# A change to a kernel

A Trainium2 kernel in raw Bass. Each change is traced through the code before it is run; then its result is given, and at the end why.

## The inputs

The reference program's inputs, by name, type and shape:

~~~text
L0_attn_x: float32 [8, 512, 128]
L0_attn_W_q: float32 [128, 128]
L0_attn_b_q: float32 [128]
L0_attn_W_k: float32 [128, 128]
L0_attn_b_k: float32 [128]
L0_attn_W_v: float32 [128, 128]
L0_attn_b_v: float32 [128]
L0_attn_W_o: float32 [128, 128]
L0_attn_b_o: float32 [128]
L0_attn_rel_k_table: float32 [5, 8]
L0_attn_rel_v_table: float32 [5, 8]
L0_ffn_Wqkv: float32 [6, 128, 3072]
L0_ffn_q_scale: float32 [6, 64]
L0_ffn_k_scale: float32 [6, 64]
L0_ffn_Wo: float32 [6, 1024, 128]
L0_ffn_ln_g: float32 [6, 128]
L0_ffn_ln_b: float32 [6, 128]
L0_ffn_W1: float32 [6, 128, 682]
L0_ffn_b1: float32 [6, 682]
L0_ffn_W2: float32 [6, 341, 128]
L0_ffn_b2: float32 [6, 128]
~~~

## The kernel

This version passes the check below. Parts that the changes do not touch are left out, as marked.

~~~python
from contextlib import ExitStack
import numpy as np
import concourse.bass as bass
from concourse import mybir
from concourse.alu_op_type import AluOpType as ALU
F32 = mybir.dt.float32
F32R = mybir.dt.float32r
BF16 = mybir.dt.bfloat16
I32 = mybir.dt.int32
ACT = mybir.ActivationFunctionType
X = mybir.AxisListType.X
P = 128
B, N, D = 8, 512, 128
TPS = N // P
H = 16
HA = D // H
HB = 64
INNER = H * HB
W = 32
NW = P // W
PAIRS = H // 2
# ... lines 22 to 27 left out
HB1 = HB + 1
# ... lines 29 to 31 left out
C_MQ = C_ROPE + 4 * TPS * HB
C_MQ0 = C_MQ + 2 * W
C_FAR = C_MQ0 + 2 * W
C_FART = C_FAR + P
C_SEL = C_FART + P
# ... lines 37 to 41 left out
def constants():
    c = np.zeros((P, NCONST), np.float32)
    c[:, C_ID:C_ID + P] = np.eye(P, dtype=np.float32)
    half = np.arange(0, HB, 2, dtype=np.float32)
    inv_freq = (np.float32(1.0) / np.float32(10000.0) ** (half / np.float32(HB))).astype(np.float32)
    t = np.arange(N, dtype=np.float32)
    freqs = (t[:, None] * inv_freq[None, :]).astype(np.float32)
    base = ((half + np.float32(0.4 * HB)) / np.float32(1.4 * HB)).astype(np.float32)
    power = ((t - N // 2) / np.float32(W // 2)).astype(np.float32)
# ... lines 51 to 57 left out
    rope = np.stack(tables).astype(np.float32).reshape(4, TPS, P, HB).transpose(2, 0, 1, 3)
    c[:, C_ROPE:C_MQ] = rope.reshape(P, -1)
    r, k2 = np.arange(P)[:, None] % W, np.arange(2 * W)[None, :]
    shut = np.where((k2 < r) | (k2 > r + W), MASKED, 0.0)
    c[:, C_MQ:C_MQ + 2 * W] = shut
    first = (np.arange(P)[:, None] % (2 * W) < W) & (k2 < W)
    c[:, C_MQ0:C_MQ0 + 2 * W] = np.where(first, MASKED, shut)
    far = np.where(np.arange(P)[None, :] >= np.arange(P)[:, None], MASKED, 0.0)
    c[:, C_FAR:C_FAR + P] = far
    row, query = np.arange(P)[:, None] % (2 * W), np.arange(P)[None, :]
    c[:, C_SEL:C_SEL + P] = np.where(query < W, query == row, query % W + W == row)
# ... lines 69 to 78 left out
def bc(ap, where, n):
    ap = ap.unsqueeze(where)
    return ap.broadcast_to([n if i == where else m for i, m in enumerate(ap.shape)])
def rsqrt_steps(eng, sem, count, y, x, half_x, tmp, steps=3):
# ... lines 83 to 113 left out
def rsqrt_beside(eng, sem, count, y, x, seeds, tmp, steps=3):
# ... lines 115 to 128 left out
for name, columns in (("w_pad", 2 * H * 4 * HA), ("w_all", 3 * D), ("wo", D), ("bias", 4 * D), ("rel", 2 * 3 * HA),
                      ("b_pad", 2 * (H // 4)), ("r_pad", 1)):
    end = max((place.stop for place in PARAMS.values()), default=0)
    PARAMS[name] = slice(end, end + columns)
NPARAMS = PARAMS["r_pad"].stop
def parameters(Wq, bq, Wk, bk, Wv, bv, Wo, bo, rel_k, rel_v):
    G = 4
# ... lines 136 to 142 left out
    rows = [np.broadcast_to(b.reshape(H // G, G, 1, HA), (H // G, G, 4, HA)).reshape(H // G, P).T for b in (bq, bk)]
    p[:, PARAMS["b_pad"]] = np.concatenate(rows, 1)
    p[:, PARAMS["r_pad"]] = np.tile(rel_k[0], P // HA)[:, None]
    return p
def relative_attention(nc, x, const, params, state, total, rank):
    with ExitStack() as ctx:
        sb = lambda n, s, d=F32: ctx.enter_context(nc.sbuf_tensor(n, s, d))
        sem = lambda n: ctx.enter_context(nc.semaphore(n))
        G = 4
# ... lines 152 to 167 left out
        par = sb("a_par", [P, NPARAMS])
        w_pad = par[:, PARAMS["w_pad"]].rearrange("p (i h r d) -> p i h r d", i=2, h=H, r=4)
        w_all, wo = par[:, PARAMS["w_all"]], par[:, PARAMS["wo"]]
        bias = par[:, PARAMS["bias"]].rearrange("p (i d) -> p i d", i=4)
        rel = par[:, PARAMS["rel"]].rearrange("p (i r d) -> p i r d", i=2, r=3)
        b_pad = par[:, PARAMS["b_pad"]].rearrange("p (i n) -> p i n", i=2)
        r_pad = par[:, PARAMS["r_pad"]]
# ... lines 175 to 224 left out
        slots, m_turns, last = {}, {}, [(0, 0)] * 3
        def has_slot(name, operations):
            k = len(slots) % 3
            fills, used = last[k]
            slots[name] = (k, fills + 1, used, used + operations)
            last[k] = (fills + 1, used + operations)
# ... lines 231 to 249 left out
        for y in range(GROUPS):
            s, p = divmod(y, NG)
            for j in range(PIECES):
                naturals_take(y + 1, j)
                has_slot(("turn", y, j), 1)
# ... lines 255 to 272 left out
        def bank(name, a=None):
# ... lines 274 to 301 left out
        def _(sp):
            for s in range(B):
                sp.dma_start(normed[:, s, :, :], x[s].rearrange("(t p) d -> p t d", p=P)).then_inc(x_in[s], 16)
                if s == 0:
                    sp.dma_start(par[:], params).then_inc(par_in, 16)
# ... lines 307 to 312 left out
        def _(pool):
# ... lines 314 to 316 left out
            def join_queries(y):
                wait_used(pool, ("proj", y, 0))
                if y >= NG:
                    wait_used(pool, ("turn", y - NG, PIECES - 1))
                pool.tensor_tensor(qT[:, y % NG, :], high[:, 0, :].bitcast(F32), lowT[:, 0, :], ALU.add).then_inc(joined, 1)
            def join_keys(y):
                wait_used(pool, ("proj", y, 1))
                for r in range(G):
                    rows = slice(32 * r, 32 * (r + 1))
                    pool.wait_ge(joined, JOINS * y + 1 + r)
                    pool.tensor_tensor(kT[rows, y % NG, r, 1:N], high[rows, 1, 0:N - 1].bitcast(F32), lowT[rows, 1, 0:N - 1],
                                       ALU.add).then_inc(joined, 1)
                pool.wait_ge(joined, JOINS * (y + 1))
            def add_bias(s):
                pool.wait_ge(xo_in, 16 * s + 16)
                pool.tensor_tensor(xo[:], xo[:], bc(bias[:, 3, :], 1, TPS), ALU.add).then_inc(xo_made, 1)
# ... lines 333 to 340 left out
            def near_values(s):
# ... lines 342 to 344 left out
                for i in range(2):
                    pool.tensor_tensor(per_tile_head(pv_near[:, i, :, :]), per_tile_head(near[:, s % 2, :, 2 + 2 * i, :]),
                                       bc(p01[:, i, :, :], 3, HA), ALU.mult).then_inc(pool_chain, 1)
# ... lines 348 to 359 left out
            for n, (i, r) in enumerate(((0, 2), (1, 2), (0, 1), (1, 1))):
                pool.tensor_tensor(per_head(near_bias[:, 1 + n, :]), per_head(bias[:, 1 + i, :]),
                                   bc(rel[:, i, r, :], 1, H), ALU.add).then_inc(bias_made, 1)
            pool.wait_ge(bias_made, 5)
            pool.tensor_tensor(per_head(far_v_bias), per_head(far_v_bias), bc(rel[:, 1, 0, :], 1, H),
# ... lines 365 to 367 left out
            pool.tensor_tensor(b_low[:], b_pad[:], bc(part[:, 0:2], 2, NG), ALU.mult).then_inc(bias_made, 1)
            pool.wait_ge(bias_made, 8)
            pool.tensor_tensor(b_low[:], b_low[:], bc(rank["const"][:, C_ONE:C_ONE + 2], 2, NG), ALU.add).then_inc(bias_made, 1)
            pool.tensor_tensor(b_pad[:], b_pad[:], bc(part[:, 2:4], 2, NG), ALU.mult).then_inc(bias_made, 1)
# ... lines 372 to 394 left out
        def _(pe):
# ... lines 396 to 401 left out
            def project(y, i):
                s, g = divmod(y, NG)
                me = ("proj", y, i)
                wait_slot(pe, me)
                if g == 0:
                    wait_m_used(pe, ("x", s))
                pe.matmul(bank(me, 0), w_pad[:, i, G * g:G * (g + 1), :, :].rearrange("p h r d -> p (h r d)"),
                          xT[:, 1:N + 1], start=True, stop=True).then_inc(filled(me), 1)
# ... lines 410 to 416 left out
            def shut(target, mask):
                pe.matmul(target, rank["id_bf"][:], bc(mask, 1, target.shape[1]) if len(target.shape) == 3 else mask,
                          start=True, stop=False, skip_group_check=True)
            def score(target, left, right):
                return pe.matmul(target, left, right, start=False, stop=True, skip_group_check=True)
# ... lines 422 to 447 left out
            def turned(y, j):
                me = ("turn", y, j)
# ... lines 450 to 469 left out
            def values(y, kt):
                s, g = divmod(y, NG)
                for j in ((0, 1), (2, 3), (4,), ())[kt]:
                    wait_used(pe, ("turn", y, j))
# ... lines 474 to 480 left out
                for r in range(G):
                    done = pe.matmul(O[32 * r:32 * (r + 1), P * kt:N], va[:, s % 2, kt, G * g + r, :], probs[:, r, at:at + n],
                                     start=(kt == 0), stop=(kt == 2), skip_group_check=True)
# ... lines 484 to 491 left out
            def turn_sums(s, i):
# ... lines 493 to 497 left out
                for g in range(NG):
                    at = 144 * (i % 2) + 36 * g
                    done = pe.matmul(bank(me, i // 2)[:, at:at + 36], sumsT[:, g, P * TILES[i]:P * (TILES[i] + 1)], keep,
                                     start=True, stop=True, skip_group_check=True)
# ... lines 502 to 517 left out
            for i in range(2):
                project(0, i)
# ... lines 520 to 522 left out
            for y in (1, 2):
                for i in range(2):
                    project(y, i)
# ... lines 526 to 530 left out
            for y in range(GROUPS):
                s, p = divmod(y, NG)
                for j in range(PIECES):
# ... lines 534 to 547 left out
                    if j == 2 and y + 3 < GROUPS:
                        project(y + 3, 0)
# ... lines 550 to 555 left out
                if y + 3 < GROUPS:
                    project(y + 3, 1)
# ... lines 558 to 567 left out
        def _(act):
# ... lines 569 to 583 left out
            def weights(y, j):
                me = ("turn", y, j)
# ... lines 586 to 634 left out
        def _(dve):
# ... lines 636 to 647 left out
            def maximum(y, j):
                me = ("nat", y, j)
                wait_filled(dve, me)
                pair = maxima[:, y % 2, 2 * (j % 2):2 * (j % 2) + 2, :]
                if j < 2:
                    target, source = pair[:, :, 4], bank(me)
                elif j < 4:
                    target, source = pair[:, :, 0:4], bank(me).rearrange("p a (t c) -> p a t c", t=TPS)
                else:
                    target, source = maxima[:, y % 2, :, 5], bank(me).rearrange("p a (h c) -> p (a h) c", h=2)
                dve.tensor_reduce(target, source, X, ALU.max).then_inc(used(me), 1)
            def near_scores(s):
                for i in range(2):
                    dve.wait_ge(prods, 2 * s + i + 1)
                    dve.tensor_reduce(s01[:, i, :, :], per_tile_head(prod[:, i, :, :]), X, ALU.add).then_inc(s01_ready, 1)
# ... lines 663 to 668 left out
            def negate_maxima(y):
                s, g = divmod(y, NG)
                heads = slice(G * g, G * (g + 1))
                for j in range(PIECES):
                    wait_used(dve, ("nat", y, j))
                dve.tensor_reduce(maxima[:, y % 2, :, 6], maxima[:, y % 2, :, 0:3], X, ALU.max).then_inc(top_ready, 1)
# ... lines 675 to 686 left out
            def less_maxima(y):
                wait_m_filled(dve, ("neg", y))
                if y >= 2:
                    wait_used(dve, ("turn", y - 2, PIECES - 1))
                dve.tensor_tensor(qm[:, y % 2, :], qT[:, y % NG, :].bitcast(F32), M[:], ALU.add).then_inc(m_used, 1)
            def normalize(s):
# ... lines 693 to 698 left out
                halves = lambda v: v.rearrange("p (a t) h -> p a (t h)", a=2)
                dve.tensor_tensor(halves(den[:]), o[:, :, :, HA], halves(p_sum[:]), ALU.add).then_inc(used(me), 1)
# ... lines 701 to 706 left out
                dve.tensor_tensor(per_tile_head(on[:]), per_tile_head(on[:]), bc(rden[:], 3, HA), ALU.mult).then_inc(fin, 1)
# ... lines 708 to 711 left out
            def norm(first, last, chained):
                for i in range(first, last):
# ... lines 714 to 716 left out
                dve.wait_ge(stats_made, last)
                for i in range(first, last):
                    dve.bn_aggr(mv[:, i, :], stats[:, i, :]).then_inc(mv_made, 1)
                dve.wait_ge(mv_made, last)
                now = slice(first, last)
# ... lines 722 to 725 left out
                for i in range(first, last):
                    dve.tensor_scalar(tiles[:, i, :], tiles[:, i, :], mv[:, i, 0:1], rstd[:, i:i + 1],
                                      ALU.subtract, ALU.mult).then_inc(norm_made, 1)
# ... lines 729 to 733 left out
            for r in range(G):
                rows = slice(32 * r, 32 * (r + 1))
                dve.tensor_copy(kT[rows, :, r, 0], rank["const"][rows, C_SHUT:C_SHUT + 1].broadcast_to([32, NG])).then_inc(filled_in, 1)
# ... lines 737 to 766 left out
def windowed_layers(nc, Wqkv, qs, ks, Wout, ln_g, ln_b, W1, b1, W2, b2, state, total, rank, out):
    with ExitStack() as ctx:
        sb = lambda n, s, d=F32: ctx.enter_context(nc.sbuf_tensor(n, s, d))
        sem = lambda n: ctx.enter_context(nc.semaphore(n))
        VALUES = 3
        w_hi, w_lo = sb("w_hi", [P, 3 * INNER], F32R), sb("w_lo", [P, 3 * INNER], F32R)
        w_out = sb("w_out", [P, PAIRS, D])
        qk_scale = sb("qk_scale", [P, 4, HB])
        rope = sb("rope", [P, 4, TPS, HB])
# ... lines 776 to 790 left out
        qT = sb("qT", [P, PAIRS, P])
        kT = sb("kT", [P, 2, PAIRS, W + P])
        va = sb("va", [P, VALUES, 2, PAIRS, HB1])
        vs = sb("vs", [P, 2, 3, PAIRS, HB1])
        m = sb("m", [P, 2, PAIRS])
        shared = sb("shared", [P, 3, INNER])
        e = shared[:, 0, :].rearrange("p (j r k) -> p j r k", j=PAIRS, r=2)
        pw = shared[:, 1, :].rearrange("p (j r k) -> p j r k", j=PAIRS, r=2)
        pT = shared[:, 2, :].rearrange("p (j q) -> p j q", j=PAIRS)
        hT = shared[:].rearrange("p a (b n) -> p (a b) n", b=2).rearrange("p (a j) n -> p a j n", a=2)
        rden = sb("rden", [P, 2, PAIRS])
        on = sb("on", [P, PAIRS, 2, HB])
        oT = sb("oT", [P, PAIRS, P])
        credit = sb("credit", [P, 48])
        zeros = sb("zeros", [P, PAIRS, W])
# ... lines 806 to 812 left out
        PS = ctx.enter_context(nc.psum_tensor("PS", [P, 8, 512], F32))
        ident = rank["const"][:, C_ID:C_ID + P]
        mask_bf, mean_w = rank["mask_bf"], rank["mean_w"]
        sel_bf = mask_bf[:, C_SEL - C_MQ:C_SEL - C_MQ + P]
        mask_q = {t: mask_bf[:, 2 * W * (t == 0):2 * W * (t == 0) + 2 * W] for t in range(TPS)}
# ... lines 818 to 822 left out
        VS_IN = 16 * 8
        THIRDS = (2, 1, 0)
        def placed(par, w):
            return ((0, None, 1, 2), (0, 1, 2, None))[par][w]
# ... lines 827 to 829 left out
        vs_in = [sem("vs_in0"), sem("vs_in1")]
        out_done = sem("out_done")
        hi_made, lo_made, rope_made = sem("hi_made"), sem("lo_made"), sem("rope_made")
        hi1_made, lo1_made = sem("hi1_made"), sem("lo1_made")
        xh_made, xl_made = sem("xh_made"), sem("xl_made")
        q_mm, k_mm, v_mm = sem("q_mm"), sem("k_mm"), sem("v_mm")
        sqq_made, sqk_made = sem("sqq_made"), sem("sqk_made")
        rq_made, rk_made = sem("rq_made"), sem("rk_made")
        ss_made = sem("ss_made")
        half_made, ln_made, seed_made, rn_more = sem("half_made"), sem("ln_made"), sem("seed_made"), sem("rn_more")
        addq_made, addk_made = sem("addq_made"), sem("addk_made")
        qn_made, kn_made = sem("qn_made"), sem("kn_made")
        carried = sem("carried")
# ... lines 843 to 849 stand in the diff
        pt_mm, pT_made = sem("pt_mm"), sem("pT_made")
        pv_begun, s_begun, carry_begun = sem("pv_begun"), sem("s_begun"), sem("carry_begun")
        pv_mm = sem("pv_mm")
        rden_made, on_made = sem("rden_made"), sem("on_made")
        ot_mm = sem("ot_mm")
        oT_made = sem("oT_made")
        y_mm = sem("y_mm")
        attn_done = sem("attn_done")
        fsf_made, mean_mm, cen_made = sem("fsf_made"), sem("mean_mm"), sem("cen_made")
        sqf_made, var_mm, f_chain, rb_mm = sem("sqf_made"), sem("var_mm"), sem("f_chain"), sem("rb_mm")
        xn_made, fh_made, fl_made = sem("xn_made"), sem("fh_made"), sem("fl_made")
        g_mm, a_mm = sem("g_mm"), sem("a_mm")
        gel_made, h_made = sem("gel_made"), sem("h_made")
# ... lines 863 to 874 left out
        def at(T, back, n, i):
            return n * (T - back + CREDIT) + i
# ... lines 877 to 879 left out
            if t == 0:
                return s, 1
            if t == 2 and not (isinstance(s, int) and s == B - 1):
                return s + 1, 0
            return None
        def half_source(s, half, rows):
            first = N // 2 * half + (1 if rows.start == 0 else 0)
            return state[rows, bass.ds(s, 1), first:first + N // 2].rearrange("p a n -> p (a n)")
        def halves(lay, s, half):
            return 2 * (lay * B + s) + half
        def half_free(eng, lay, s, half):
            eng.wait_ge(v_mm, 2 * (lay * (B * TPS) + s * TPS + 2 * half - 2 + CREDIT))
        def number(lay, s, t):
# ... lines 893 to 898 stand in the diff
            eng.wait_ge(xh_made, 2 * halves(lay, s, half) + 2)
            cols = slice(N // 2 * half, N // 2 * (half + 1))
            for n, rows in enumerate((slice(0, 64), slice(64, P))):
                if n:
                    eng.wait_ge(xl_made, 2 * halves(lay, s, half) + 1)
                eng.tensor_tensor(xl[rows, cols], half_source(s, half, rows), xh[rows, cols].bitcast(F32),
                                  ALU.subtract).then_inc(xl_made, 1)
        def third(i):
            return slice(INNER * i, INNER * (i + 1))
        def last_projected(eng, lay):
            eng.wait_ge(v_mm, 2 * (lay * (B * TPS) + CREDIT))
        def feed_forward(eng, step):
            for i in range(B // 2):
                step(i, i + 1 if i + 1 < B // 2 else None)
        @block.sync
        def _(sp):
            def load_out(lay):
                sp.dma_start(w_out[:], Wout[bass.ds(lay, 1), :, :].rearrange("a (j p) d -> p (a j) d", p=P)).then_inc(wout_in, 16)
            def load_attention(lay):
# ... lines 918 to 920 left out
                for i, v in enumerate((qs, ks)):
                    v = v[bass.ds(lay, 1), :]
                    wide = v.broadcast_to([P, HB])
# ... lines 924 to 939 left out
            def layer(lay, prefetch):
                def slot(lay, s, t, ages):
                    T = number(lay, s, t)
                    sm, tm = before(s, t)
                    if 1 in ages:
                        sp.wait_ge(v_made, at(T, 1, 2, 2))
                        sp.wait_ge(pv_mm, at(T, 3, 2, 2))
                        now, here, last = tm % 2, room(s, t, 1), room(s, t, 2)
                        for par in range(2):
                            r = 2 * W * par
                            for to, tile, row, n in [(r, last, P - W, W)] + [(r + W, here, 0, W)]:
                                sp.dma_start(vs[to:to + n, now, 0, :, :], va[row:row + n, tile, par, :, :]).then_inc(vs_in[now], 16)
                            for w in range(1, NW):
                                k = placed(par, w)
                                if k is not None:
                                    sp.dma_start(vs[r:r + 2 * W, now, k, :, :],
                                                 va[W * (w - 1):W * (w + 1), here, par, :, :]).then_inc(vs_in[now], 16)
# ... lines 957 to 960 left out
                sp.wait_ge(qt_mm, 2 * (lay * (B * TPS) + B * TPS + CREDIT))
# ... lines 962 to 977 left out
        def _(pool):
# ... lines 979 to 986 left out
            def scale_rope(lay):
                pool.wait_ge(scale_in, 96 * lay + 96)
                pool.wait_ge(rk_made, 2 * (lay * (B * TPS) + CREDIT))
                pool.wait_ge(rq_made, 2 * (lay * (B * TPS) + CREDIT))
                for i in range(4):
                    pool.tensor_tensor(rope[:, i, :, :],
                                       rank["const"][:, C_ROPE + i * TPS * HB:C_ROPE + (i + 1) * TPS * HB].rearrange("p (t d) -> p t d", t=TPS),
                                       bc(qk_scale[:, i, :], 1, TPS), ALU.mult).then_inc(rope_made, 1)
            def rope_and_scale(lay, s, t):
# ... lines 996 to 1000 left out
                def scale(i, added, done):
                    pool.wait_ge(added, at(T, 0, 1, 1))
                    h = mine[:, i, :].rearrange("p (h d) -> p h d", h=H)
                    pool.tensor_tensor(h, h, bc(rn[:, H * i:H * (i + 1)], 2, HB), ALU.mult).then_inc(done, 1)
                add(1, rk_made, addk_made)
                add(0, rq_made, addq_made)
# ... lines 1007 to 1009 left out
                scale(0, addq_made, qn_made)
                scale(1, addk_made, kn_made)
                new = next_half(s, t)
                if new is not None:
                    pool.wait_ge(kn_made, at(T, 0, 1, 1))
                    split_rest(pool, lay, *new)
                    pool.wait_ge(xl_made, 2 * halves(lay, *new) + 2)
            def layer(lay, follows):
# ... lines 1018 to 1021 left out
                def slot(lay, s, t, ages):
                    T = number(lay, s, t)
                    if 1 in ages:
                        pool.wait_ge(kT_made, at(T, 2, 2, 2))
                        pool.wait_ge(s_mm, at(T, 3, 1, 1))
                        pool.sem_inc(carry_begun, 1)
                        pool.tensor_copy(kT[:, 1 - t % 2, :, 0:W], kT[:, t % 2, :, P:P + W]).then_inc(carried, 1)
                    if list(ages) == CLOSING:
                        norm(0)
                    if 0 in ages:
                        rope_and_scale(lay, s, t)
                    if (s, t) == (2, 3):
                        pool.wait_ge(hi1_made, lay + 1)
                        pool.tensor_tensor(w1_lo[:], w1_raw[:], w1_hi[:].bitcast(F32), ALU.subtract).then_inc(lo1_made, 1)
                attention(pool, lay, slot)
                def step(old, new):
# ... lines 1038 to 1041 left out
                    if follows and old == 1:
                        last_projected(pool, lay + 1)
                        for n, i in enumerate(THIRDS):
                            pool.wait_ge(hi_made, 3 * (lay + 1) + n + 1)
                            pool.tensor_tensor(w_lo[:, third(i)], w_raw[:, third(i)], w_hi[:, third(i)].bitcast(F32),
                                               ALU.subtract).then_inc(lo_made, 1)
# ... lines 1048 to 1058 left out
        def _(pe):
            def split_matmul(out, hi, lo, w_hi, w_lo):
                pe.matmul(out, hi, w_hi, start=True, stop=False)
                pe.matmul(out, lo, w_hi, start=False, stop=False)
                return pe.matmul(out, hi, w_lo, start=False, stop=True)
            def project(i, c, bank, t, done):
                cols = slice(INNER * i + 512 * c, INNER * i + 512 * (c + 1))
                split_matmul(PS[:, bank, :], xh[:, P * t:P * (t + 1)], xl[:, P * t:P * (t + 1)],
                             w_hi[:, cols], w_lo[:, cols]).then_inc(done, 1)
            def turn(bank, source, done):
                for j in range(4):
                    last = pe.transpose(PS[:, bank, P * j:P * (j + 1)], source(j), ident)
                last.then_inc(done, 1)
            def score_pairs(t, pairs):
                for pair in pairs:
                    for w in range(NW):
                        for par in range(2):
                            rows = slice(HB * par, HB * (par + 1))
                            last = pe.matmul(PS[W * w:W * (w + 1), 2 + par, 2 * W * pair:2 * W * (pair + 1)],
                                             qT[rows, pair, W * w:W * (w + 1)],
                                             kT[rows, t % 2, pair, W * w:W * (w + 2)],
                                             start=False, stop=True, skip_group_check=True)
                return last
            def mix_values(s, t, c, done):
                for pair in range(4 * c, 4 * (c + 1)):
                    for par in range(2):
                        rows = slice(2 * W * par, 2 * W * (par + 1))
                        for w in range(NW):
                            k = placed(par, w)
                            v = va[rows, room(s, t), par, pair, :] if k is None else vs[rows, t % 2, k, pair, :]
                            last = pe.matmul(PS[W * w:W * (w + 1), (0, 2)[c] + par, HB1 * (pair % 4):HB1 * (pair % 4 + 1)],
                                             pT[rows, pair, W * w:W * (w + 1)], v, start=True, stop=True,
                                             skip_group_check=True)
                last.then_inc(done, 1)
            def slot(lay, s, t, ages):
                T = number(lay, s, t)
                (s1, tile1), (s2, tile2) = before(s, t, 1), before(s, t, 2)
                project_new, score, mix = 0 in ages, 1 in ages, 2 in ages
                closing, ending = list(ages) == CLOSING, list(ages) == LAST
# ... lines 1098 to 1106 stand in the diff
                        pe.wait_ge(rk_made, at(T, 0, 2, c + 1))
                    turn(4 + c, lambda j: roped(0)(4 * c + j), qt_mm)
                def turn_k(c):
                    pe.wait_ge(kn_made, at(T, 1, 1, 1))
                    if mix:
                        pe.wait_ge(on_made, at(T, 2, 2, 1))
                    turn(c, lambda j: roped(1)(4 * c + j), kt_mm)
                def turn_mixed(c):
                    if score:
                        pe.wait_ge(qT_made, at(T, 1, 2, c + 1))
                    pe.wait_ge(on_made, at(T, 2, 2, c + 1))
                    turn(oT_at + c, lambda j: on[:, 4 * c + j, :, :].rearrange("p r d -> p (r d)"), ot_mm)
                def mix_half(c):
                    pe.wait_ge(pT_made, at(T, 2, 2, c + 1))
                    pe.sem_inc(pv_begun, 1)
                    mix_values(s2, tile2, c, pv_mm)
                def score_half(c):
                    pe.wait_ge(carried, at(T, 1, 1, 1))
                    pe.wait_ge(qT_made, at(T, 1, 2, c + 1))
# ... lines 1126 to 1141 stand in the diff
                if closing:
                    pe.wait_ge(v_made, at(T, 1, 2, 2))
                    pe.wait_ge(rq_made, at(T, 1, 2, 2))
                    for a in range(2):
                        mean(lay, 0, a, 6 + a)
                if ending:
                    pe.wait_ge(ffw_in, FFW_IN * lay + FFW_IN)
# ... lines 1149 to 1171 stand in the diff
                if ending:
                    pe.wait_ge(xn_made, 2 * lay * B + 3)
                    hidden(lay, 0, 0, 1)
                if score:
                    if s == 0 and t == 1:
                        pe.wait_ge(ffn_done, lay * B + B)
                    turn_k(0)
                if mix:
                    turn_mixed(0)
                if closing:
                    for a in range(2):
                        spread(lay, 0, a, 6 + a)
                if score:
                    turn_k(1)
                if mix:
                    turn_mixed(1)
                if ending:
                    hidden(lay, 0, 0, 2)
                if score:
                    pe.wait_ge(on_made, at(T, 2, 2, 2))
                    for par in range(2):
# ... lines 1193 to 1205 stand in the diff
                T = number(lay, 0, 0)
                i, c, bank = OPENING[n]
                if n == 0:
                    pe.wait_ge(xl_made, 2 * halves(lay, 0, 0) + 2)
                if c == 0:
                    pe.wait_ge(lo_made, 3 * lay + {2: 1, 1: 2, 0: 3}[i])
                if n == 1:
                    pe.wait_ge(fl_made, lay * B)
                if n == 2:
                    pe.wait_ge(v_made, at(T, 0, 2, 1))
                if n in (3, 4):
                    pe.wait_ge(rk_made, at(T, 0, 2, n - 2))
                if n == 5:
                    pe.wait_ge(rq_made, at(T, 0, 2, 1))
                project(i, c, bank, 0, {2: v_mm, 1: k_mm, 0: q_mm}[i])
            def mean(lay, i, a, bank):
                pe.wait_ge(fsf_made, 2 * (lay * B + i * 2 + a) + 2)
                pe.matmul(PS[:, bank, :], mean_w[:], fsf[:, a, 0:N], start=True, stop=True).then_inc(mean_mm, 1)
            def variance(lay, i, a, bank):
                pe.wait_ge(sqf_made, lay * B + i * 2 + a + 1)
                for t in range(TPS):
                    last = pe.matmul(PS[:, bank, TPS * a + t:TPS * a + t + 1], sqf[:, a, P * t:P * (t + 1)], mean_w[:, 0:1],
                                     start=True, stop=True, skip_group_check=True)
                last.then_inc(var_mm, 1)
            def spread(lay, i, a, bank):
                pe.wait_ge(f_chain, (lay * (B // 2) + i + 1) * RN_OPS)
                for t in range(TPS):
                    last = pe.transpose(PS[:, bank, P * t:P * (t + 1)],
                                        rstd[:, TPS * a + t:TPS * a + t + 1].broadcast_to([P, P]), ident)
                last.then_inc(rb_mm, 1)
            def hidden(lay, i, a, j):
# ... lines 1237 to 1240 left out
                for k, (sem_read, done) in enumerate(((gel_made, g_mm), (h_made, a_mm))):
                    bank = 4 + (6 * a + 2 * j + k) % 4
                    pe.wait_ge(sem_read, 3 * U + j + 1)
                    cols = slice(FF * (1 - k) + o, FF * (1 - k) + o + w)
                    split_matmul(PS[0:w, bank, :], w1_hi[:, cols], w1_lo[:, cols], fh[:, a, :], fl[:, a, :]).then_inc(done, 1)
            def output(lay, i, a):
# ... lines 1247 to 1249 left out
                for j, (o, w) in enumerate(FC):
                    last = pe.matmul(PS[:, a, :], w2[0:w, j, :], hT[0:w, a, j, :], start=(j == 0), stop=(j == 2))
                last.then_inc(y2_mm, 1)
# ... lines 1253 to 1299 left out
            for s in range(B):
# ... lines 1301 to 1303 left out
                for t in range(TPS):
                    last = pe.transpose(PS[:, 2 + s % 4, P * t:P * (t + 1)], state[:, s, 1 + P * t:1 + P * (t + 1)], ident)
                last.then_inc(out_mm, 1)
        @block.scalar
        def _(act):
# ... lines 1309 to 1315 left out
            def split_half(lay, s, half):
                half_free(act, lay, s, half)
                act.wait_ge(ffn_done, lay * B + s + 1)
                act.wait_ge(xl_made, 2 * halves(lay, s, half))
                cols = slice(N // 2 * half, N // 2 * (half + 1))
                for rows in (slice(0, 64), slice(64, P)):
                    copy(xh[rows, cols], half_source(s, half, rows)).then_inc(xh_made, 1)
# ... lines 1323 to 1331 left out
            def square(T, i, c, bank, projected, done):
                act.wait_ge(projected, at(T, 0, 2, c + 1))
                act.wait_ge(ss_made, at(T, 1, 2, i + 1))
                act.activation(sq[:, i, 512 * c:512 * (c + 1)], PS[:, bank, :], ACT.Square).then_inc(done, 1)
            def values(lay, s, t, c, bank):
                T = number(lay, s, t)
                act.wait_ge(pv_mm, at(T, 3, 2, 2))
                if s * TPS + t >= 2:
                    act.wait_ge(vs_in[t % 2], VS_IN * (lay * (B * 2) + s * 2 + t // 2))
                act.wait_ge(v_mm, at(T, 0, 2, c + 1))
                copy(va[:, room(s, t), :, 4 * c:4 * (c + 1), 0:HB],
                     PS[:, bank, :].rearrange("p (j r d) -> p r j d", j=4, r=2)).then_inc(v_made, 1)
            def opening(lay, n):
                i, c, bank = OPENING[n]
                if i == 2:
                    values(lay, 0, 0, c, bank)
                else:
                    square(number(lay, 0, 0), i, c, bank, (q_mm, k_mm)[i], (sqq_made, sqk_made)[i])
            def slot(lay, s, t, ages):
                T = number(lay, s, t)
                p = t % 2
                def weigh(c):
                    act.wait_ge(pt_mm, at(T, 3, 2, c + 1))
                    act.wait_ge(e_made, at(T, 2, 2, c + 1))
                    act.activation(pw[:, 4 * c:4 * (c + 1), :, :], e[:, 4 * c:4 * (c + 1), :, :], ACT.Exp).then_inc(pw_made, 1)
                ending = list(ages) == LAST
                def pairs(buffer, c, bank, done):
                    copy(buffer[:, 4 * c:4 * (c + 1), :], PS[:, bank, :].rearrange("p (j q) -> p j q", j=4)).then_inc(done, 1)
# ... lines 1360 to 1366 stand in the diff
                    act.wait_ge(kt_mm, at(T, 1, 2, c + 1))
                    copy(kT[:, 1 - p, 4 * c:4 * (c + 1), W:],
                         PS[:, c, :].rearrange("p (j q) -> p j q", j=4)).then_inc(kT_made, 1)
                def turned_q(c):
# ... lines 1371 to 1388 stand in the diff
                    turned_weights(1)
                if 0 in ages:
                    square(T, 0, 1, 7, q_mm, sqq_made)
                if 1 in ages:
                    turned_q(0)
                    turned_q(1)
                if 0 in ages:
                    values(lay, s, t, 1, 6)
                if 1 in ages:
                    turned_k(0)
                if 2 in ages:
                    act.wait_ge(y_mm, at(T, 3, 1, 1))
                    if ending:
                        gate(lay, 0, 0, 0)
                    for c in range(2):
                        if c and 1 in ages:
                            turned_k(1)
                        act.wait_ge(ot_mm, at(T, 2, 2, c + 1))
                        pairs(oT, c, (0 if ending else 4) + c, oT_made)
# ... lines 1408 to 1410 left out
                elif 1 in ages:
                    turned_k(1)
                if 0 in ages:
# ... lines 1414 to 1423 left out
            def gate(lay, i, a, j):
# ... lines 1425 to 1428 left out
                act.activation(gel[0:w, (3 * a + j) % 2, :], PS[0:w, 4 + (6 * a + 2 * j) % 4, :], ACT.Gelu,
# ... lines 1430 to 1467 left out
        def _(dve):
            def center(lay, i, a, bank):
# ... lines 1470 to 1472 left out
                dve.tensor_tensor(cen[:, a, :], fsf[:, a, 0:N], PS[:, bank, :], ALU.subtract).then_inc(cen_made, 1)
            def deviations(lay, i, bank):
                V = lay * (B // 2) + i
                dve.wait_ge(var_mm, lay * B + i * 2 + 2)
                dve.tensor_scalar(var[:], PS[:, bank, 0:2 * TPS], 1e-5, None, ALU.add).then_inc(f_chain, 1)
                dve.wait_ge(f_chain, V * RN_OPS + 1)
                rsqrt_beside(dve, f_chain, V * RN_OPS + 1, rstd[:], var[:], seeds[:], f_tmp[:])
            def norm(lay, i, a, bank):
# ... lines 1481 to 1483 left out
                dve.tensor_tensor(cen[:, a, :], cen[:, a, :], PS[:, bank, :], ALU.mult).then_inc(xn_made, 1)
# ... lines 1485 to 1489 left out
                dve.tensor_tensor(fl[:, a, :], cen[:, a, :], fh[:, a, :].bitcast(F32), ALU.subtract).then_inc(fl_made, 1)
            def swapped(a):
                return bass.AP(a.tensor, a.offset + 32, [list(a.ap[0]), [64, 8], [-32, 2], [1, 32]])
            def rope_half(T, t, i, c, bank, squared, turned, added, done):
                dve.wait_ge(squared, at(T, 0, 2, c + 1))
                dve.wait_ge(turned, at(T, 2, 2, 2))
                dve.wait_ge(added, at(T, 1, 1, 1))
                src = PS[:, bank, :].rearrange("p (h d) -> p h d", h=8)
                cols = slice(512 * c, 512 * (c + 1))
                o1 = t1[:, t % 2, i, cols].rearrange("p (h d) -> p h d", h=8)
                o2 = t2[:, i, cols].rearrange("p (h d) -> p h d", h=8)
                dve.tensor_tensor(o1, src, bc(rope[:, 2 * i, t, :], 1, 8), ALU.mult)
                dve.tensor_tensor(o2.rearrange("p h (a d) -> p h a d", a=2), swapped(PS[:, bank, :]),
                                  bc(rope[:, 2 * i + 1, t, :].rearrange("p (a d) -> p a d", a=2), 1, 8),
                                  ALU.mult).then_inc(done, 1)
            def square_sum(T, i, squared):
                dve.wait_ge(squared, at(T, 0, 2, 2))
                dve.tensor_reduce(ss[:, H * i:H * (i + 1)], sq[:, i, :].rearrange("p (h d) -> p h d", h=H),
                                  X, ALU.add).then_inc(ss_made, 1)
# ... lines 1509 to 1512 left out
            def opening(lay, n):
                T = number(lay, 0, 0)
                i, c, bank = OPENING[n]
                if n == 1:
                    dve.wait_ge(rope_made, 4 * lay + 4)
                    dve.wait_ge(lo_made, 3 * lay + 3)
                if i == 1:
                    rope_half(T, 0, 1, c, bank, sqk_made, kt_mm, addk_made, rk_made)
                if i == 0:
                    rope_half(T, 0, 0, c, bank, sqq_made, qt_mm, addq_made, rq_made)
            def lengths(T):
                square_sum(T, 0, sqq_made)
                square_sum(T, 1, sqk_made)
                half_squares(T)
            def slot(lay, s, t, ages):
# ... lines 1528 to 1544 stand in the diff
                        center(lay, 0, a, 6 + a)
                if ending:
                    norm(lay, 0, 1, 7)
                if 0 in ages:
                    rope_half(T, t, 1, 0, 4, sqk_made, kt_mm, addk_made, rk_made)
                    rope_half(T, t, 1, 1, 5, sqk_made, kt_mm, addk_made, rk_made)
# ... lines 1551 to 1556 stand in the diff
                        dve.wait_ge(ot_mm, at(T, 3, 2, c + 1))
                        bank = (0, 2)[c]
                        o = PS[:, bank:bank + 2, 0:4 * HB1].rearrange("p r (j e) -> p r j e", e=HB1)
                        js = slice(4 * c, 4 * (c + 1))
                        dve.reciprocal(rden[:, :, js], o[:, :, :, HB]).then_inc(rden_made, 1)
                        dve.wait_ge(rden_made, 2 * (T - 2) + c + 1)
# ... lines 1563 to 1572 stand in the diff
                if 2 in ages:
                    dve.wait_ge(y_mm, at(T, 2, 1, 1))
                    dve.wait_ge(ffn_done, lay * B + s2 + 1)
                    now = state[:, bass.ds(s2, 1), 1 + P * tile2:1 + P * (tile2 + 1)]
                    dve.tensor_tensor(now, PS[:, 2 if ending else 4, 0:P].unsqueeze(1), now, ALU.add).then_inc(attn_done, 1)
                if ending:
                    hidden(lay, 0, 0, 2)
            def hidden(lay, i, a, j):
                U = lay * B + i * 2 + a
                o, w = FC[j]
                dve.wait_ge(a_mm, 3 * U + j + 1)
                dve.wait_ge(gel_made, 3 * U + j + 3)
                dve.scalar_tensor_tensor(hT[0:w, a, j, :], PS[0:w, 4 + (6 * a + 2 * j + 1) % 4, :],
                                         b1c[0:w, 0, j:j + 1], gel[0:w, (3 * a + j) % 2, :],
                                         ALU.add, ALU.mult).then_inc(h_made, 1)
            def feed(lay, follows):
# ... lines 1589 to 1591 left out
                def finish(i, a):
# ... lines 1593 to 1597 left out
                    dve.scalar_tensor_tensor(now, PS[:, a, :], b2c[:, 0:1], now, ALU.add, ALU.add).then_inc(ffn_done, 1)
# ... lines 1599 to 1634 left out
            tile_counts = ((v_mm, 2), (pv_mm, 2), (attn_done, 1), (oT_made, 2), (on_made, 2), (y_mm, 1), (ot_mm, 2),
                           (qt_mm, 2), (kt_mm, 2), (k_mm, 2), (q_mm, 2), (sqq_made, 2), (sqk_made, 2), (rq_made, 2),
                           (rk_made, 2), (addq_made, 1), (addk_made, 1), (ss_made, 2), (qn_made, 1), (kn_made, 1),
                           (carried, 1), (qT_made, 2), (kT_made, 2), (v_made, 2), (s_mm, 1), (e_made, 2), (pw_made, 2),
                           (pt_mm, 2), (pT_made, 2))
# ... lines 1640 to 1643 left out
            for n, i in enumerate(THIRDS):
                dve.wait_ge(hi_made, n + 1)
                dve.tensor_tensor(w_lo[:, third(i)], w_raw[:, third(i)], w_hi[:, third(i)].bitcast(F32),
                                  ALU.subtract).then_inc(lo_made, 1)
# ... lines 1648 to 1655 left out
            for s in range(B):
                dve.wait_ge(out_mm, s + 1)
                dve.tensor_tensor(total[:, s, :, :], PS[:, 2 + s % 4, :].rearrange("p (t d) -> p t d", t=TPS),
# ... lines 1659 to 1685 left out
~~~

## The check

Each version is built for the chip and then run in the instruction-level simulator with its race detector on. The run must end, and the outputs must be finite and agree with the reference within bounds. A version can fail by a data race, a semaphore race, a deadlock, NaN or inf, wrong values, a read of memory that it has not written, or a refusal by the build. The simulator fills memory that was never written with NaN and refuses most reads of bytes that still belong to an earlier tile.

## Change 1, to the kernel above

~~~diff
--- before.py
+++ after.py
@@ -843,7 +843,7 @@
         qt_mm, kt_mm = sem("qt_mm"), sem("kt_mm")
         qT_made, kT_made = sem("qT_made"), sem("kT_made")
         v_made = sem("v_made")
-        s_mm = sem("s_mm")
+        s0_mm, s_mm = sem("s0_mm"), sem("s_mm")
         m_made = sem("m_made")
         e_made = sem("e_made")
         pw_made = sem("pw_made")
@@ -893,6 +893,8 @@
             return lay * (B * TPS) + s * TPS + t
         def before(s, t, n=1):
             return (s, t - n) if t >= n else (s - 1, t - n + TPS)
+        def after(s, t):
+            return (s, t + 1) if t + 1 < TPS else (s + 1, 0)
         def split_rest(eng, lay, s, half):
             half_free(eng, lay, s, half)
             eng.wait_ge(ffn_done, lay * B + s + 1)
@@ -1098,9 +1100,10 @@
                 oT_at, y_at = (0, 2) if ending else (4, 4)
                 roped = lambda i: lambda j: t1[:, tile1 % 2, i, P * j:P * (j + 1)]
                 def turn_weights(c):
-                    pe.wait_ge(e_made, at(T, 2, 2, 2))
+                    if c:
+                        pe.wait_ge(e_made, at(T, 2, 2, 2))
                     pe.wait_ge(pw_made, at(T, 2, 2, c + 1))
-                    turn(2 + c, lambda j: pw[:, 4 * c + j, :, :].rearrange("p r k -> p (r k)"), pt_mm)
+                    turn(3 * c, lambda j: pw[:, 4 * c + j, :, :].rearrange("p r k -> p (r k)"), pt_mm)
                 def turn_q(c):
                     pe.wait_ge(qn_made, at(T, 1, 1, 1))
                     if project_new:
@@ -1126,16 +1129,15 @@
                     pe.wait_ge(kT_made, at(T, 1, 2, c + 1))
                     pe.sem_inc(s_begun, 1)
                     return score_pairs(tile1, range(4 * c, 4 * (c + 1)))
-                if project_new:
-                    if t % 2 == 0:
-                        pe.wait_ge(xl_made, 2 * halves(lay, s, t // 2) + 2)
+                if (s, t) == (0, 1):
                     pe.wait_ge(rq_made, at(T, 1, 2, 2))
                     project(2, 0, 7, t, v_mm)
-                    if s == 0 and t == 1:
-                        pe.wait_ge(rk_made, at(T, 1, 2, 2))
+                    pe.wait_ge(rk_made, at(T, 1, 2, 2))
                 pe.wait_ge(attn_done, at(T, 3, 1, 1))
                 if project_new:
                     project(1, 0, 4, t, k_mm)
+                    if mix:
+                        turn_weights(0)
                     project(1, 1, 5, t, k_mm)
                     pe.wait_ge(v_made, at(T, 1, 2, 2))
                     project(0, 0, 6, t, q_mm)
@@ -1149,23 +1151,25 @@
                     pe.wait_ge(hi1_made, lay + 1)
                     pe.wait_ge(lo1_made, lay + 1)
                     hidden(lay, 0, 0, 0)
+                if mix and not project_new:
+                    turn_weights(0)
+                    turn_weights(1)
                 if mix:
-                    turn_weights(0)
+                    pe.wait_ge(vs_in[tile2 % 2], VS_IN * (lay * (B * 2) + s2 * 2 + tile2 // 2) + VS_IN)
+                    mix_half(0)
+                if mix and project_new:
+                    turn_weights(1)
                 if project_new:
                     pe.wait_ge(v_made, at(T, 0, 2, 1))
                     project(0, 1, 7, t, q_mm)
-                if mix:
-                    turn_weights(1)
-                    pe.wait_ge(vs_in[tile2 % 2], VS_IN * (lay * (B * 2) + s2 * 2 + tile2 // 2) + VS_IN)
-                    mix_half(0)
                 if score:
                     turn_q(0)
                     turn_q(1)
+                if mix:
+                    mix_half(1)
                 if project_new:
                     pe.wait_ge(rq_made, at(T, 0, 2, 1))
                     project(2, 1, 6, t, v_mm)
-                if mix:
-                    mix_half(1)
                 if closing:
                     for a in range(2):
                         variance(lay, 0, a, 6)
@@ -1193,13 +1197,19 @@
                         rows = slice(HB * par, HB * (par + 1))
                         pe.matmul(PS[:, 2 + par, :], sel_bf[rows, :], bc(mask_q[tile1][rows, :], 1, PAIRS),
                                   start=True, stop=False, skip_group_check=True)
-                    score_half(0)
+                    score_half(0).then_inc(s0_mm, 1)
                 if mix:
                     pe.wait_ge(oT_made, at(T, 2, 2, 2))
                     for pair in range(PAIRS):
                         last = pe.matmul(PS[:, y_at, 0:P], w_out[:, pair, :], oT[:, pair, :],
                                          start=(pair == 0), stop=(pair == PAIRS - 1))
                     last.then_inc(y_mm, 1)
+                if project_new and (s, t) != (B - 1, TPS - 1):
+                    s_next, t_next = after(s, t)
+                    if t_next % 2 == 0:
+                        pe.wait_ge(xl_made, 2 * halves(lay, s_next, t_next // 2) + 2)
+                    pe.wait_ge(rq_made, at(T, 0, 2, 2))
+                    project(2, 0, 7, t_next, v_mm)
                 if score:
                     score_half(1).then_inc(s_mm, 1)
             def opening(lay, n):
@@ -1360,7 +1370,7 @@
                 def turned_weights(c):
                     act.wait_ge(pv_mm, at(T, 3, 2, c + 1))
                     act.wait_ge(pt_mm, at(T, 2, 2, c + 1))
-                    pairs(pT, c, 2 + c, pT_made)
+                    pairs(pT, c, 3 * c, pT_made)
                 def turned_k(c):
                     act.wait_ge(s_mm, at(T, 3, 1, 1))
                     act.wait_ge(carried, at(T, 2, 1, 1))
@@ -1371,18 +1381,19 @@
                     act.wait_ge(s_mm, at(T, 2, 1, 1))
                     act.wait_ge(qt_mm, at(T, 1, 2, c + 1))
                     pairs(qT, c, 4 + c, qT_made)
+                if 2 in ages:
+                    weigh(0)
                 if ending:
                     shift(lay, 1)
                 if 0 in ages:
                     values(lay, s, t, 0, 7)
                     square(T, 1, 0, 4, k_mm, sqk_made)
                 if 2 in ages:
-                    weigh(0)
+                    turned_weights(0)
                 if 0 in ages:
                     square(T, 1, 1, 5, k_mm, sqk_made)
                 if 2 in ages:
                     weigh(1)
-                    turned_weights(0)
                 if 0 in ages:
                     square(T, 0, 0, 6, q_mm, sqq_made)
                 if 2 in ages:
@@ -1528,17 +1539,17 @@
                 T = number(lay, s, t)
                 s2, tile2 = before(s, t, 2)
                 closing, ending = list(ages) == CLOSING, list(ages) == LAST
+                def less_maximum(tile, c):
+                    js = slice(4 * c, 4 * (c + 1))
+                    scores = PS[:, 2:4, 256 * c:256 * (c + 1)].rearrange("p r (j k) -> p r j k", j=4)
+                    dve.tensor_reduce(m[:, :, js], scores, X, ALU.max).then_inc(m_made, 1)
+                    dve.wait_ge(m_made, 2 * tile + c + 1)
+                    dve.wait_ge(pw_made, at(tile, 1, 2, c + 1))
+                    dve.tensor_tensor(e[:, js, :, :].rearrange("p j r k -> p r j k"), scores,
+                                      bc(m[:, :, js], 3, 2 * W), ALU.subtract).then_inc(e_made, 1)
                 if 2 in ages:
                     dve.wait_ge(s_mm, at(T, 2, 1, 1))
-                    dve.tensor_reduce(m[:].rearrange("p r j -> p (r j)"),
-                                      PS[:, 2:4, :].rearrange("p r (j k) -> p (r j) k", j=PAIRS), X, ALU.max).then_inc(m_made, 1)
-                    dve.wait_ge(m_made, T - 1)
-                    for c in range(2):
-                        js = slice(4 * c, 4 * (c + 1))
-                        dve.wait_ge(pw_made, at(T, 3, 2, c + 1))
-                        dve.tensor_tensor(e[:, js, :, :].rearrange("p j r k -> p r j k"),
-                                          PS[:, 2:4, 256 * c:256 * (c + 1)].rearrange("p r (j k) -> p r j k", j=4),
-                                          bc(m[:, :, js], 3, 2 * W), ALU.subtract).then_inc(e_made, 1)
+                    less_maximum(T - 2, 1)
                 if closing:
                     dve.wait_ge(addq_made, at(T, 1, 1, 1))
                     for a in range(2):
@@ -1551,6 +1562,8 @@
                     rope_half(T, t, 0, 0, 6, sqq_made, qt_mm, addq_made, rq_made)
                 if 2 in ages:
                     for c in range(2):
+                        if 0 in ages and c:
+                            rope_half(T, t, 0, 1, 7, sqq_made, qt_mm, addq_made, rq_made)
                         if closing and c:
                             deviations(lay, 0, 6)
                         dve.wait_ge(pv_mm, at(T, 2, 2, c + 1))
@@ -1563,10 +1576,14 @@
                         dve.tensor_tensor(on[:, js, :, :].rearrange("p j r d -> p r j d"), o[:, :, :, 0:HB],
                                           bc(rden[:, :, js], 3, HB), ALU.mult).then_inc(on_made, 1)
                 if 0 in ages:
-                    rope_half(T, t, 0, 1, 7, sqq_made, qt_mm, addq_made, rq_made)
+                    if 2 not in ages:
+                        rope_half(T, t, 0, 1, 7, sqq_made, qt_mm, addq_made, rq_made)
                     lengths(T)
                 if closing:
                     norm(lay, 0, 0, 6)
+                if 1 in ages:
+                    dve.wait_ge(s0_mm, T)
+                    less_maximum(T - 1, 0)
                 if ending:
                     for j in range(2):
                         hidden(lay, 0, 0, j)
~~~

### Trace

**1. Hunks in order.**
- Semaphore `s0_mm` is added. It is not in `tile_counts`.
- Helper `after(s, t)` is added.
- `turn_weights(c)` targets bank `3*c` (0, 3) instead of `2+c`, and only c=1 waits for `e_made`.
- `project(2, 0, 7, t, v_mm)` stays at its old place only for slot (0,1). `turn_weights(0)` moves between the two k projections.
- `mix_half(0)`, `turn_weights(1)` and `mix_half(1)` move earlier or around `project` and `turn_q`.
- `score_half(0)` increments `s0_mm`. The next tile's v projection into bank 7 goes between `y_mm` and `score_half(1)`.
- ACT: `turned_weights` reads bank `3*c`; `weigh(0)` and `turned_weights(0)` move up.
- DVE: maximum and subtraction become `less_maximum(tile, c)`, one per half. c=1 runs at the head of the slot.
- DVE: the bank 7 `rope_half` moves into the mixed-value loop.
- DVE: `less_maximum(T - 1, 0)` runs near the slot's end behind `s0_mm`.

**2. Bank 0 for the turned weights.** Is bank 0 free at `turn_weights(0)` in slot T? In slot T-1, `turn_k(0)` wrote bank 0 and ACT's `turned_k(0)` read it. PE's `score_half(0)` in that slot waited `kT_made` for c=0, so the read is finished. `mix_half(0)` then writes banks 0 and 1 after `pT_made` count 1, which ACT posts on completing its bank 0 copy. Later `turn_k(c)` waits `on_made` at(T,2,2,1), after DVE's read of banks 0 and 1. Closed.

**3. Bank 3 for c=1.** `turn_weights(1)` keeps `pe.wait_ge(e_made, at(T, 2, 2, 2))`, so both score halves of tile T-2 have been read. `mix_half(1)` writes banks 2 and 3 after `pT_made` count 2, hence after ACT's copy from bank 3. The mask matmuls wait `on_made` count 2. Closed.

**4. Counts of the new maximum.** Slot T=1 runs `less_maximum(0, 0)`: `m_made` 1, wait 2·0+0+1 = 1. Slot T=2 runs (0,1): wait 2; then (1,0): wait 3. A middle slot T=10 runs (8,1): wait 18; then (9,0): wait 19. The layer's last slot handles only (T-2,1). `s0_mm` is raised once per scored tile, and tile T-1 is the T-th counting from zero with no credit, so `dve.wait_ge(s0_mm, T)` matches. The `pw_made` wait at(tile,1,2,c+1) is the predecessor tile's weight, so `e` half c has been read before it is overwritten. ACT's `weigh(0)` wants `e_made` 2(T-2+CREDIT)+1, which DVE raised in slot T-1. These agree.

**5. The early v projection.** Does `v_mm` stay ordered? Tile T's c=1 is issued in slot T before tile T+1's c=0, so the sequence remains c0, c1, c0, c1. A threshold of 2n is still reached by the last projection of tile n-1, because `project(2, 1, ...)` follows the k and q projections. `half_free` therefore still protects `xh` and `xl`. Bank 7 was last read by the rope of q1; `pe.wait_ge(rq_made, at(T, 0, 2, 2))` covers it, and that rope itself waited for ACT's square. Slot (0,1) projects its own v0; slot (7,3) projects none; slot (0,1) also projects for (0,2) and waits the second half's `xl_made`. Coverage is complete for the printed calls. How `attention` passes `s` is left out.

**6. Possible circular waits.** PE at the end of slot t=1 waits for half 1's `xl_made`. Pool makes it in `rope_and_scale` for t=0, after `kn_made` of that tile, so it depends on an earlier slot. Half 0 of s+1 comes from t=2 and is needed at the end of t=3. The ACT call of `split_half` is in omitted lines.

DVE's moved `rope_half` for q1 needs ACT's `square(T, 0, 1, 7, ...)`, which follows `turned_weights(1)`, which follows PE's `turn_weights(1)`, which precedes the q1 projection. `mix_half(1)` needs only `pT_made` and comes before the v1 projection. `less_maximum(T - 1, 0)` waits `s0_mm`, which PE raises after `on_made` count 2; DVE has already posted that. The `attn_done` addition follows, and PE's `y_mm` does not wait for it. No cycle appears in the printed lines.

**7. Does anything separate the new DVE read from `score_half(1)`?** The reader is
`scores = PS[:, 2:4, 256 * c:256 * (c + 1)]` with c=0: banks 2 and 3, columns 0 to 255, all 128 partitions, read twice (reduce and subtract). Its start condition is `s0_mm` ≥ T, posted by the last matmul of `score_half(0)`.

The later writer is `score_half(1).then_inc(s_mm, 1)`: pairs 4 to 7 write `PS[W * w:W * (w + 1), 2 + par, 2 * W * pair:...]`. These are columns 256 to 511 of the same banks 2 and 3, in all four quadrants. The columns are disjoint, but each bank and quadrant is the same.

Does PE wait for the read? Take slot T=10, tile 9. After `s0_mm` reaches 10, PE waits `oT_made`, issues eight output matmuls, waits possibly `xl_made`, waits `rq_made` count for tile 10, issues three v matmuls, and then waits `carried`, `qT_made` and `kT_made` for tile 9. DVE posts `rq_made` for tile 10 before `lengths(T)`, and `lengths` comes before `less_maximum(9, 0)`. ACT's `qT_made` and `kT_made` depend on `qt_mm`, `kt_mm` and older `s_mm`. `oT_made` depends on `ot_mm`, hence on `on_made`, also before the maximum. None depends on `e_made` or `m_made` for (9,0).

So PE may write the banks while DVE reads them. The intervening matmuls only delay PE; they are no semaphore.

**8. Does disjointness save it?** The Trainium skill's page "PSUM — Partial Sum Buffer" says two engines in the same bank and quadrant collide even at different addresses, and it asks for semaphore guarding by bank × quadrant. The hardware raises an error rather than stalling, and the reader mostly gets wrong data. The unchanged code is consistent with that rule: `rope_half` waits `squared`, ordering a DVE read behind an ACT read of the same bank. The old maximum waited `s_mm` for all eight pairs, so PE was out of both banks. The split removes that protection for c=0.

**9. Remaining places.** `less_maximum(T - 2, 1)` waits `s_mm`, and PE next writes bank 3 only behind `e_made` count 2, so that half is guarded. In the closing slot there is no next projection, so the c=0 read has even less between it and `score_half(1)`. The `hT` writes over `e` and `pw` in the ending slot follow `pv_mm` of both halves, hence after the weights were read. The DVE operands keep their engine and one PSUM source each, so they are legal.

**10. Weighing.** Bookkeeping, buffer reuse and progress hold in what is printed. The one fault is the unordered pair on banks 2 and 3: the DVE maximum and subtraction of half 0 against PE's scores of half 1, in every scoring slot. The forecast is a PSUM bank conflict reported as a data race. The remaining doubt is whether the detector compares banks or only the disjoint bytes.

Verdict before the run: it fails with a data race (chance of passing: 27 in 100).

### Result

The version failed with a data race.

~~~text
PsumBankConflict: PSUM bank conflict (core 0): PE WRITE(PS) and the earlier DVE READ(PS) both use PSUM bank 2, partitions 0-31, and nothing orders them: the earlier instruction is DVE instruction #684 and engine PE is only synchronized with DVE instructions through #680.
Prior Instruction I-30634 : DVE TensorReduce wait:S[s0_mm]>=R[DVE_tmp_30631] out=[dt.float32@m_set:[[16, 128], [8, 2], [1, 4]]] in=[dt.float32@PS_set+1024:[[4096, 128], [512, 2], [64, 4], [1, 64]]] op=AluOpType.max axis=AxisListType.X  update:S[m_made]++1
Current Instruction I-10565 :  PE Matmult out=[dt.float32@PS_set+1280:[[4096, 32], [1, 64]]] in=[dt.float32@kT_set+640:[[2560, 64], [1, 64]], dt.float32@qT_set+512:[[1024, 64], [1, 32]]] start_tensor_calc=False stop_tensor_calc=True tile_size=(64, 32) tile_position=(0, 0) 
~~~

## Trying a fix

Step 7 found it. PE's output at PS_set+1280 is bank 2, pair 4, from `score_half(1)`. DVE #684 reads PS_set+1024, half 0, in `less_maximum(T - 1, 0)`. PE knows DVE only through #680. PE must wait for that half's `e_made`, after both reads.

~~~diff
--- before.py
+++ after.py
@@ -1212,4 +1212,5 @@
                     project(2, 0, 7, t_next, v_mm)
                 if score:
+                    pe.wait_ge(e_made, at(T, 1, 2, 1))
                     score_half(1).then_inc(s_mm, 1)
             def opening(lay, n):
~~~

The count is 2(T - 1 + CREDIT) + 1, raised by the subtraction that follows the reduce, so both reads of banks 2 and 3 end first. DVE needs `s0_mm` and earlier work, not `s_mm` of this tile, and `attn_done` comes later, so no cycle shows. The output and early v matmuls still run beside the reads. Left-out waits, such as those in `half_squares`, or a fault hidden by this one remain the risk. Chance of passing: 84 in 100.

The patched version passed the check.

The run confirms that the `e_made` wait orders PE behind both reads of half 0 and brings no cycle; it was not run on a chip. This cures the fault. The `y_mm` and early v matmuls may still overlap the reads; `score_half(1)` no longer may. "PE must wait for that half's `e_made`" is too strong: putting half 1 in other, properly guarded banks would also do. The forecast's `half_squares` waits are left-out lines.

## Why change 1 failed

The PSUM skill page gives the rule that decides the case: two engines are kept apart by bank × quadrant, not by address, so disjoint columns do not help. Before the change, DVE read only after `dve.wait_ge(s_mm, at(T, 2, 1, 1))`, with all eight pairs written. On a chip an overlap would raise `PSUM_COLLISION` and mostly corrupt the read, by that page; not run.

The trace in hindsight. The forecast of the failure was right, by the right cause. Step 7 decided it and step 8 supplied the bank × quadrant rule. The result settles step 10's doubt: for two engines in PSUM the checker compares bank and quadrant, not bytes. The message names only the reduce; the subtraction that step 10 also names was exposed the same way, and the patched version covers both, because the subtraction raises `e_made`. Step 9's closing-slot remark rests on `CLOSING`, whose value is not printed, and steps 5 and 6 leave `attention` and the `split_half` call open. The patched version passed with those parts unchanged, and no second fault showed.

To carry over. When a semaphore is split so that a reader starts on half of a PSUM result, check that the writer's remaining matmuls go to other banks (or quadrants), or that a semaphore orders them and the read, one way or the other; disjoint columns do not separate them.
